# A change to a kernel

A Trainium2 kernel in raw Bass. Each change is traced through the code before it is run; then its result is given, and at the end why.

## The inputs

From the reference program:

~~~python
kernel_name = 'mk_prb_d1_jaxref_r8_d39e0a'
_drawn_inputs = setup_inputs
def setup_inputs(seed: int=0):
    np.random.seed(seed)
    _w = jnp.asarray
    def _L0_attn_setup():
        import jax, jax.numpy as jnp
        import numpy as np
        NUM_BUCKETS = 63
        def _rp_bucket(N):
            rel = jnp.arange(N)[None, :] - jnp.arange(N)[:, None]
            half = NUM_BUCKETS // 2
            return (jnp.clip(rel, -half, half) + half).astype(jnp.int32)
        key = jax.random.key(seed)
        ks = jax.random.split(key, 7)
        B, N, C, H = (4, 128, 128, 16)
        hd = C // H
        g = lambda k, shp, sc: jax.random.normal(k, shp, jnp.float32) * sc
        return {'x': g(ks[0], (B, N, C), 1.0), 'w_qkv': g(ks[1], (3 * C, C), C ** (-0.5)), 'w_proj': g(ks[2], (C, C), C ** (-0.5)), 'b_proj': jnp.zeros((C,), jnp.float32), 'rpe_q_table': g(ks[3], (H, hd, NUM_BUCKETS), 0.02), 'rpe_k_table': g(ks[4], (H, hd, NUM_BUCKETS), 0.02), 'rpe_v_table': g(ks[5], (H, NUM_BUCKETS, hd), 0.02)}
    _L0_attn_in = _L0_attn_setup()
    def _L0_ffn_setup():
        import jax, jax.numpy as jnp
        import numpy as np
        E = 64
        K = 6
        CAP = 64
        ROUTE_SCALE = 1.0
        key = jax.random.key(seed)
        ks = jax.random.split(key, 9)
        B, S, D, I = (2, 128, 128, 88)
        SI = 2 * I
        s = 0.02
        return {'x': jax.random.normal(ks[0], (B, S, D), jnp.float32), 'gate_w': jax.random.normal(ks[1], (E, D), jnp.float32) * s, 'gate_b': jnp.zeros((E,), jnp.float32), 'w1': jax.random.normal(ks[2], (E, I, D), jnp.float32) * s, 'w2': jax.random.normal(ks[3], (E, D, I), jnp.float32) * s, 'w3': jax.random.normal(ks[4], (E, I, D), jnp.float32) * s, 'ws1': jax.random.normal(ks[5], (SI, D), jnp.float32) * s, 'ws2': jax.random.normal(ks[6], (D, SI), jnp.float32) * s, 'ws3': jax.random.normal(ks[7], (SI, D), jnp.float32) * s}
    _L0_ffn_in = _L0_ffn_setup()
    _d = {'L0_attn_x': _L0_attn_in['x'], 'L0_attn_w_qkv': _L0_attn_in['w_qkv'], 'L0_attn_w_proj': _L0_attn_in['w_proj'], 'L0_attn_b_proj': _L0_attn_in['b_proj'], 'L0_attn_rpe_q_table': _L0_attn_in['rpe_q_table'], 'L0_attn_rpe_k_table': _L0_attn_in['rpe_k_table'], 'L0_attn_rpe_v_table': _L0_attn_in['rpe_v_table'], 'L0_ffn_gate_w': _L0_ffn_in['gate_w'], 'L0_ffn_gate_b': _L0_ffn_in['gate_b'], 'L0_ffn_w1': _L0_ffn_in['w1'], 'L0_ffn_w2': _L0_ffn_in['w2'], 'L0_ffn_w3': _L0_ffn_in['w3'], 'L0_ffn_ws1': _L0_ffn_in['ws1'], 'L0_ffn_ws2': _L0_ffn_in['ws2'], 'L0_ffn_ws3': _L0_ffn_in['ws3']}
    _x0 = _d['L0_attn_x']
    _d['L0_attn_x'] = jax.random.normal(jax.random.fold_in(jax.random.key(seed), 1), (4, 1024, 128), dtype=_x0.dtype)
    del _x0
    return _d
def setup_inputs(seed=0):
    import zlib
    import numpy as np
    out = dict(_drawn_inputs(seed))
    spreads = {'L0_attn_b_proj': (0.0, 0.367), 'L0_ffn_gate_b': (0.0, 0.8)}
    factors = {'L0_attn_rpe_q_table': 39.96,
     'L0_attn_rpe_k_table': 64.0,
     'L0_attn_rpe_v_table': 16.493,
     'L0_ffn_gate_w': 8.0,
     'L0_ffn_w1': 8.0,
     'L0_ffn_w2': 8.0,
     'L0_ffn_w3': 8.0,
     'L0_ffn_ws1': 8.0,
     'L0_ffn_ws2': 8.0,
     'L0_ffn_ws3': 8.0}
    for name, (base, spread) in spreads.items():
        noise = np.random.default_rng([zlib.crc32(name.encode()), seed]).standard_normal(out[name].shape)
        drawn = base * np.exp(spread * noise) if base else spread * noise
        out[name] = jnp.asarray(drawn.astype(out[name].dtype))
    for name, factor in factors.items():
        out[name] = (out[name] * factor).astype(out[name].dtype)
    return out
~~~

## The kernel

This version passes the check below. Parts that the changes do not touch are left out, as marked.

~~~python
from contextlib import ExitStack
import concourse.bass as bass
from concourse import mybir
F32 = mybir.dt.float32
BF16 = mybir.dt.bfloat16
I32 = mybir.dt.int32
ALU = mybir.AluOpType
ACT = mybir.ActivationFunctionType
AX = mybir.AxisListType
P = 128
COMBOS = 6
K_PART = [0, 0, 1, 1, 0, 2]
Q_PART = [0, 1, 0, 1, 2, 0]
TILE = 32
WIN = 3 * TILE
SPAN = 6 * TILE
# ... lines 17 to 27 stand in the diff
BLOCK = 1024
PER_HEAD = 1007
# ... lines 30 to 32 left out
LAG = 6
RING = 5
BIG = 1.0e30
def wait(eng, sem, value):
    if not isinstance(value, int) or value > 0:
        eng.wait_ge(sem, value)
def span(lo, hi, half):
    lo, hi = max(lo, 512 * half), min(hi, 512 * half + 512)
    return (lo, hi) if lo < hi else None
# ... lines 42 to 50 left out
def program(nc, x, wqkvg, w_proj, b_proj, rk_far, rq_far, rk_dist, rq_dist, rv_rows, rv_far,
            gate_b, w13, w2, ws1, ws3, ws2, ident_c, tri_c, kconst_c, vmask_c, slot_c, out):
    B, N, C = x.shape
    T = B * N
    NB = T // P
    G = T // 512
    H = 16
    HD = C // H
    HEADS = B * H
    NJ = N // P
    E = gate_b.shape[1]
    I = w13.shape[3]
# ... lines 63 to 65 left out
    CAP = 64
# ... lines 67 to 69 left out
    with ctx:
        def sb(name, shape, dt=F32):
            return ctx.enter_context(nc.sbuf_tensor(name, shape, dt))
        def sem(name):
            return ctx.enter_context(nc.semaphore(name))
        def dram(name, shape, dt=F32):
            return nc.dram_tensor(name, shape, dt, kind="Internal").ap()
        q_stack = dram("q_stack", [H * HD, COMBOS, T], BF16)
        k_stack = dram("k_stack", [H * HD, COMBOS, T], BF16)
        q_far = dram("q_far", [H, 6, T], BF16)
        k_far = dram("k_far", [H, 6, T], BF16)
        zero_d = dram("zero_d", [3, N], BF16)
        tab_stack = dram("tab_stack", [H * HD, COMBOS, 2, P], BF16)
        dq_d = dram("dq_d", [P, DROW])
        toe_d = dram("toe_d", [H, REACH, HD])
        aj_d = dram("aj_d", [2, 3, P, N], BF16)
# ... lines 86 to 88 left out
        X = sb("X", [P, NB, C])
        XNA = sb("XNA", [P, NB, C])
        VR = sb("VR", [P, B, NJ, H, HD])
        TV = sb("TV", [P, H, VARS, HD])
# ... lines 93 to 107 stand in the diff
        ysel = sb("ysel", [P, 4, HD])
        ymask = sb("ymask", [P, 4])
        Oev = sb("Oev", [P, 2, 256])
        mx = sb("mx", [TILE, 3, TILE])
        mparts = sb("mparts", [TILE, 3, TILE], BF16)
        rden = sb("rden", [P, 4, 2])
        ident = sb("ident", [P, P])
# ... lines 115 to 122 left out
        KT = sb("KT", [P, CAP + T // 8])
# ... lines 124 to 157 left out
        QP.append(QP1)
        KP.append(KP1)
        CP.append(CP1)
        KF, fz = cut(PT, fz, [P, 512])
        EX, fz = cut(PT, fz, [P, 2, 512])
        Z, fz = cut(PT, fz, [P, 1024])
# ... lines 164 to 172 stand in the diff
        ws1_s, at = cut(WTf, at, [P, 2 * I])
        ws3_s, at = cut(WTf, at, [P, 2 * I])
        ws2_s, at = cut(WTf, at, [P, 2, C])
        bp_s, at = cut(WTf, at, [P, C])
        cqk, at = cut(WTf, at, [P, 2, 2 * H])
        st6, at = cut(WTf, at, [P, NB, 6])
        mean, at = cut(WTf, at, [P, NB])
# ... lines 180 to 215 left out
        PS = ctx.enter_context(nc.psum_tensor("PS", [P, 8, 512], F32))
# ... lines 217 to 220 left out
        psum_zeroed, pads_set = sem("psum_zeroed"), sem("pads_set")
# ... lines 222 to 225 left out
        xt_psum, xt_ready, qk_psum, qf_ready, kf_ready = (
            sem("xt_psum"), sem("xt_ready"), sem("qk_psum"), sem("qf_ready"), sem("kf_ready"))
# ... lines 228 to 240 left out
        stack_in = [sem(f"stack_in{r}") for r in range(RING)]
        keys_in = [sem(f"keys_in{r}") for r in range(RING)]
        wt_in = [sem(f"wt_in{r}") for r in range(3)]
        s1_ready, s1_read, s2_ready, s2_read = (
            sem("s1_ready"), sem("s1_read"), sem("s2_ready"), sem("s2_read"))
        top_ready, top_psum, top_read, mparts_ready, mrow_in = (
            sem("top_ready"), sem("top_psum"), sem("top_read"), sem("mparts_ready"), sem("mrow_in"))
        dq_psum, dq_copied, dq_out, dq_in = sem("dq_psum"), sem("dq_copied"), sem("dq_out"), sem("dq_in")
        aj_psum, aj_high, aj_copied, aj_mid, aj_parts, aj_out = (
            sem("aj_psum"), sem("aj_high"), sem("aj_copied"), sem("aj_mid"), sem("aj_parts"), sem("aj_out"))
# ... lines 251 to 277 left out
        def after(g, count, n=1):
# ... lines 279 to 293 left out
        def place(h):
            pair, r = divmod(h, 2 * H)
# ... lines 296 to 303 stand in the diff
        ROWS_OUT = 16 * (G + 4)
        block = ctx.enter_context(nc.Block())
        @block.sync
        def _(sp):
            def parts_out(dst, src, part, sem_):
                for n in range(0, COMBOS, 2):
# ... lines 310 to 313 left out
                    sp.dma_start(dst[:, n:n + 2, :], view).then_inc(sem_, 16)
            xv = x.rearrange("b (j p) c -> p (b j) c", p=P)
            for g in range(4):
                n = NB // 4
                sp.dma_start(X[:, n * g:n * g + n, :], xv[:, n * g:n * g + n, :]).then_inc(x_in, 16)
            for dst, src in ((tres[:, 0, :], rk_dist), (tres[:, 1, :], rq_dist), (ident[:, :], ident_c)):
                sp.dma_start(dst, src).then_inc(tabs_in, 16)
            for dst, src in ((wq_s, wqkvg), (ws1_s, ws1), (ws3_s, ws3), (wp[:, :], w_proj),
                             (cqk[:, 0, :], rk_far), (cqk[:, 1, :], rq_far)):
                sp.dma_start(dst, src).then_inc(w_in, 16)
            sp.dma_start(ws2_s[0:I], ws2.rearrange("c i d -> i c d")).then_inc(w_in, 16)
            sp.dma_start(rvr_s, rv_rows.rearrange("m h d -> m (h d)")).then_inc(w_in, 16)
            sp.dma_start(rev_s, rows(ident_c, 3, [[1, P], [1, P]])).then_inc(w_in, 16)
# ... lines 327 to 336 left out
            sp.dma_start(toe_d[:, 0:edge, :].rearrange("h m d -> h (m d)"), Z[0:H, 0:edge * HD]).then_inc(toe_out, 16)
            sp.dma_start(rows(toe_d, (edge + DIST) * HD, [[8 * HD, edge // 8], [REACH * HD, H], [1, 8 * HD]]),
                         dq_e[0:edge // 8, :].rearrange("p (h x) -> p h x", h=H)).then_inc(toe_out, 16)
            sp.dma_start(toe_d[:, edge:edge + DIST, :].rearrange("h m d -> m h d"),
                         Ym[0:DIST, 0:C].rearrange("p (h d) -> p h d", h=H)).then_inc(toe_out, 16)
            sp.dma_start(dq_d[:, 0:64], Z[:, 0:64]).then_inc(zeros_out, 16)
            sp.dma_start(dq_d[:, 64 + N:DROW], Z[:, 0:DROW - 64 - N]).then_inc(zeros_out, 16)
            sp.dma_start(zero_d, Z[0:3, 0:N // 2].bitcast(BF16)).then_inc(zeros_out, 16)
            def stores(g, p, k2):
                tok = bass.ds(g * 512, 512)
# ... lines 347 to 351 left out
                for m in range(2):
                    sp.dma_start(q_far[:, 3 * m:3 * m + 3, tok], CP[p][16 * m:16 * m + 16, :, :]).then_inc(stacks_out[p], 16)
                    sp.dma_start(k_far[:, 3 * m:3 * m + 3, tok], CP[p][32 + 16 * m:48 + 16 * m, :, :]).then_inc(stacks_out[p], 16)
            for g in range(G):
                stores(g, g % 2, g // 2)
            sp.wait_ge(zeros_out, ZEROS)
            for p in range(2):
# ... lines 359 to 384 stand in the diff
                if on(-1) and fresh(h - 1):
                    wait(sp, y_psum, h - 1)
                    own = toe_d[bass.ds(place(h - 1)[1], 1), 0:SPAN, :].rearrange("a v d -> a (v d)")
                    sp.dma_start(TOE[:, :, :].rearrange("p a b -> p (a b)"),
                                 rows(own, own.offset, [[HD, P], [1, SPAN * HD]])).then_inc(toe_in, 16)
                if on(3):
                    sp.wait_ge(dq_out, 16 * (h + 4))
                    wait(sp, aj_parts, 2 * h + 6)
# ... lines 393 to 401 stand in the diff
                if on(2):
# ... lines 403 to 411 stand in the diff
                    load_results((h - hm + 3) // 6)
                if 0 <= h < (T + P) // (2 * (C + E)):
# ... lines 414 to 424 left out
                                 LG[:, QB * q:QB * q + QB, :]).then_inc(rows_out, 16)
                if on(3):
# ... lines 427 to 433 stand in the diff
                    load_w13(sp, {13: 1, 16: 2}[h])
                    load_w2(sp, {13: 1, 16: 2}[h])
# ... lines 436 to 444 left out
                if on(4):
                    sp.wait_ge(dq_copied, h + 5)
                    wait(sp, dq_in, 16 * (h + 4))
                    sp.dma_start(dq_d[:, 64:64 + N], dq_e[:, :]).then_inc(dq_out, 16)
# ... lines 449 to 467 left out
            for r in range(RING):
                sp.wait_ge(stack_in[r], QUERIES * len(range(r, HEADS, RING)))
                sp.wait_ge(keys_in[r], KEYS * len(range(r, HEADS, RING)))
            sp.wait_ge(dq_out, 16 * HEADS)
            ov = out.rearrange("b (j p) c -> p (b j) c", p=P)
            for g in range(G):
                sp.wait_ge(pj_add, g + 1)
                sp.dma_start(ov[:, g * 4:g * 4 + 4, :], X[:, g * 4:g * 4 + 4, :]).then_inc(stored, 16)
            sp.wait_ge(stored, 16 * G)
        @block.gpsimd
# ... lines 478 to 484 stand in the diff
                pool.memset(Vst[:, J, :, :, :], 1.0)
            pool.memset(zcol[:, :], 0.0).then_inc(zcol_set, 1)
            pool.sem_inc(pads_set, 1)
# ... lines 488 to 490 left out
            def group(g, p, k2):
# ... lines 492 to 498 left out
                pool.tensor_tensor(KP[p][:, 2, :], KR, zero_row, ALU.add).then_inc(k_cut, 1)
                pool.wait_ge(c_half, g + 1)
                gstep(pool.tensor_tensor(CR[0:64, :], CR[0:64, :], CP[p][0:64, 1, :], ALU.subtract), 4)
                pool.tensor_tensor(CP[p][0:64, 2, :], CR[0:64, :], zero_row[0:64, :], ALU.add).then_inc(c_cut, 1)
# ... lines 503 to 513 left out
            def combine(n, half):
                pool.wait_ge(y_in[n // 8], 16)
                wait(pool, acc_added, 16 * (2 * n + half))
# ... lines 517 to 520 left out
            def window(h, part):
                pool.wait_ge(s2_read, SLOTS * h + 8 * part + 8)
# ... lines 523 to 526 left out
                pool.tensor_copy(WP[:, 4 * part:4 * part + 4, :], src).then_inc(win_in[part], 1)
            def iteration(i, c, peeled):
# ... lines 529 to 533 left out
                if 0 <= h - 1 < HEADS:
                    window(h - 1, 1)
                if 0 <= h + 3 < HEADS:
# ... lines 537 to 543 stand in the diff
                        pool.tensor_tensor(low[:, 1], r1, low[:, 0], ALU.subtract).then_inc(aj_parts, 1)
                if 0 <= h - (hm - SETS + 1) < SETS - 1:
# ... lines 546 to 557 left out
                if m == tiles + 1:
                    pool.wait_ge(acc_in, 64)
                    for g in range(G):
                        pool.tensor_tensor(X[:, 4 * g:4 * g + 4, :], X[:, 4 * g:4 * g + 4, :], Y[:, 4 * g:4 * g + 4, :],
                                           ALU.add).then_inc(y_added, 1)
# ... lines 563 to 573 left out
        def _(pe):
            def mm(o, l, r, start=True, stop=True):
                return pe.matmul(o, l, r, start=start, stop=stop, skip_group_check=True)
# ... lines 577 to 595 left out
            def group(g, p, k2):
                XTp = XT[:, p, :]
                pe.wait_ge(xt_ready, g + 1)
                wait(pe, cf_ready, g)
                mm(PS[:, 1, :], wq_s[:, 0:C], XTp).then_inc(qk_psum, 1)
                wait(pe, vg_copied, g)
                for q in range(4):
                    ins = mm(PS[:, 3 + q // 2, (q % 2) * 192:(q % 2) * 192 + 192], XT[:, p, q * P:(q + 1) * P],
                             wq_s[:, 2 * C:3 * C + E], start=q % 2 == 0)
# ... lines 605 to 611 stand in the diff
                pe.wait_ge(kf_ready, g + 1)
                mm(PS[0:I, 2, :], ws3_s[:, I:2 * I], XTp).then_inc(sh_psum, 1)
# ... lines 614 to 616 left out
                mm(PS[0:32, 1, :], cqk[:, 0, :], QF)
                mm(PS[32:64, 1, :], cqk[:, 1, :], KF).then_inc(c_psum, 1)
# ... lines 619 to 630 left out
            def keys_by_expert(q):
                pe.wait_ge(key_ready, q + 1)
                for a in range(4):
                    ins = pe.transpose(PS[:, 7, a * P:(a + 1) * P], RB[:, 2 * a:2 * a + 2, :].rearrange("p a e -> p (a e)"), ident[:, :])
                ins.then_inc(key_psum, 1)
            def lists_by_slot():
                pe.wait_ge(lists_ready, 1)
                for k in range(2):
# ... lines 639 to 688 stand in the diff
                if J == 0:
                    pe.wait_ge(v_ready, h + 1)
                    wait(pe, o_copied, h - 1)
                own = []
# ... lines 693 to 710 left out
            def near(h):
                own = [[(8 + 8 * q + a, 0) for a in range(8)] for q in range(4)]
# ... lines 713 to 726 left out
            def project(groups, heads):
# ... lines 728 to 733 left out
                pe.wait_ge(s2_read, SLOTS * HEADS)
# ... lines 735 to 743 left out
            def iteration(i, c, peeled):
                h = 4 * i + c
                on = lambda n: (not peeled) or 0 <= c + n < HEADS
                q_r, j_r = routing(h)
                for s in range(SLOTS):
# ... lines 749 to 752 left out
                        lists_by_slot()
                    if s == 4 and h == LISTS + 1:
# ... lines 755 to 762 stand in the diff
                        pe.transpose(PS[0:TILE, 6, 0:P], top[:, :], ident[:, :]).then_inc(top_psum, 1)
                    if s == 11 and on(4):
                        r = (h + 4) % RING
                        pe.wait_ge(stack_in[r], QUERIES * ((h + 4) // RING + 1))
                        misc_free(h, (top_read, h + 1), (on_ready, h - 1), (aj_copied, h + 4, 2))
# ... lines 768 to 777 stand in the diff
                        for a in range(2):
                            ins = pe.transpose(MISC[:, a * P:a * P + P], Oev[:, c % 2, a * P:a * P + P], ident[:, :])
                        ins.then_inc(fin_psum, 1)
                    if s == 5 and on(3):
                        r = (h + 3) % RING
                        misc_free(h, (top_read, h + 1), (dq_copied, h + 4))
                        pe.wait_ge(dq_in, 16 * (h + 4))
                        pe.wait_ge(keys_in[r], KEYS * ((h + 3) // RING + 1))
# ... lines 786 to 798 stand in the diff
                        misc_free(h, (top_read, h + 1), (on_ready, h - 1), (aj_copied, h + 4, 2), (dq_copied, h + 5))
                        pe.wait_ge(toe_in, 16 * sum(fresh(k) for k in range(h)))
                        for part in range(2):
                            pe.wait_ge(win_in[part], h)
# ... lines 803 to 823 left out
            pe.wait_ge(s1_read, SLOTS * (hm + 1))
            pe.wait_ge(s2_read, SLOTS * hm - LAG)
# ... lines 826 to 832 left out
            def hidden(e):
# ... lines 834 to 837 left out
                for m in range(4):
                    for w in range(2):
                        half, a = m // 2, m % 2
# ... lines 841 to 847 left out
            for e in range(QUADS):
# ... lines 849 to 857 left out
                for m in range(4):
                    half, a = m // 2, m % 2
# ... lines 860 to 867 left out
        def _(act):
# ... lines 869 to 874 left out
            def group(g, p, k2):
                act.wait_ge(qk_psum, 2 * g + 1)
# ... lines 877 to 910 left out
            def exps(i, c, u):
                h = 4 * i + c
                act.wait_ge(s2_ready, SLOTS * h + u + 1)
                J, half = u // 2, u % 2
                if isinstance(h, int) and h == 0 and u == 0:
                    act.wait_ge(pt_free, 1)
                if half == 0:
                    wait(act, pv_done, NJ * (h - 1) + J + 1)
                    wait(act, win_in[J // 4], h)
                act.activation(PT[:, TILE + N * J + 512 * half:TILE + N * J + 512 * half + 512],
                               PS[:, 2 + u % 2, :], ACT.Exp).then_inc(s2_read, 1)
            def project(groups):
                for g in groups:
                    act.wait_ge(pj_T, g + 1)
                    wait(act, pj_y, g - 1)
                    act.activation(CT[:, g % 2, :].rearrange("p (t q x) -> p q t x", q=4, x=TILE),
                                   PS[:, g % 2, :].rearrange("p (q t x) -> p q t x", q=4, x=TILE), ACT.Copy).then_inc(pj_Tc, 1)
            def iteration(i, c, peeled):
                h = 4 * i + c
                on = lambda n: (not peeled) or 0 <= c + n < HEADS
                for s in range(SLOTS):
# ... lines 932 to 937 left out
                    if s in (5, 6) and on(3):
                        part = s - 5
                        act.wait_ge(aj_psum, 2 * h + 7 + part)
# ... lines 941 to 985 left out
        def _(dve):
            n = [0]
            def step(ins):
# ... lines 989 to 995 stand in the diff
            ins.then_inc(bn_done, 1)
            dve.wait_ge(bn_done, 1)
            step(dve.tensor_copy(tmpn[:, 0, :], st6[:, :, 1]))
            step(dve.tensor_tensor(mean, tmpn[:, 0, :], st6[:, :, 4], ALU.add))
# ... lines 1000 to 1015 left out
            def shared_add(g):
                dve.wait_ge(z_psum, g + 1)
                dve.tensor_tensor(X[:, bass.ds(g * 4, 4), :], X[:, bass.ds(g * 4, 4), :],
                                  PS[:, 0, :].rearrange("p (q c) -> p q c", q=4), ALU.add).then_inc(z_added, 1)
# ... lines 1020 to 1064 left out
            dve.tensor_copy(identb[:, :], ident[:, :])
            step(dve.tensor_tensor(cqk[:, :, H:2 * H], cqk[:, :, H:2 * H], cqk[:, :, 0:H], ALU.subtract))
            dve.tensor_scalar(cqk[:, 1, :], cqk[:, 1, :], SC, None, ALU.mult).then_inc(cqk_scaled, 1)
            dve.wait_ge(tv_psum, 1)
            step(dve.tensor_copy(TV[:, :, :, :].rearrange("p h v d -> p v h d"),
# ... lines 1070 to 1075 stand in the diff
                ins = dve.tensor_scalar(tcol[:, blk:blk + 1], pcol, float(T - P * blk - P + 1), None, ALU.add)
            step(ins)
            step(dve.tensor_scalar(pcol, pcol, -1.0, float(P - 1), ALU.mult, ALU.add))
            dve.memset(KT[:, 0:CAP], 0.0)
            dve.memset(exb[:, :, :], 0.0).then_inc(exb_zeroed, 1)
            dve.tensor_reduce(ysel[:, :, :], ident[:, :].rearrange("p (q x d) -> p q d x", q=4, x=4), AX.X, ALU.add)
# ... lines 1082 to 1097 left out
            def route(q, j, s):
# ... lines 1099 to 1125 left out
                if s in (5, 10, 12, 15) and 3 <= j:
                    r, replace = divmod(4 * (j - 3) + (5, 10, 12, 15).index(s), 2)
                    first = lists[:, 8 * r:8 * r + 8]
# ... lines 1129 to 1138 left out
            def merge(r):
                if r == 0:
                    dve.wait_ge(halves_in, 2)
                both = KT[0:E, 0:2 * CAP]
                first = slots[:, 8 * r:8 * r + 8]
# ... lines 1144 to 1148 left out
            def tokens(part):
                key, tok, empty, dump = (tok_f[:, k, :] for k in range(4))
                if part == 0:
                    dve.wait_ge(lists_psum, 1)
                    dve.tensor_copy(key, PS[:, 7, 0:tiles]).then_inc(tok_read, 1)
# ... lines 1154 to 1171 left out
            def project(groups):
                dve.wait_ge(y_added, G)
                for g in groups:
                    dve.wait_ge(pj_y, g + 1)
                    dve.tensor_tensor(X[:, g * 4:g * 4 + 4, :], X[:, g * 4:g * 4 + 4, :],
                                      PS[:, 2 + g % 2, :].rearrange("p (a c) -> p a c", a=4), ALU.add).then_inc(pj_add, 1)
            dve.sem_inc(psum_zeroed, 1)
            def iteration(i, c, peeled):
                h = 4 * i + c
                on = lambda m: (not peeled) or 0 <= c + m < HEADS
                for s in range(SLOTS):
                    if projected(h if peeled else -1, s):
                        project(projected(h, s))
                    if s == 0 and on(0):
                        dve.wait_ge(s1_read, SLOTS * h + SLOTS)
                        wait(dve, top_psum, h)
                        dve.tensor_reduce(top[:, :], tops[:, h % 2, :, :].rearrange("p j c -> p c j"), AX.X, ALU.max).then_inc(top_ready, 1)
                    if on(1):
                        dve.wait_ge(s1_ready, SLOTS * (h + 1) + s + 1)
                        dve.tensor_reduce(tops[:, (h + 1) % 2, s // 2, 16 * (s % 2):16 * (s % 2) + 16],
                                          PS[:, s % 2, :].rearrange("p (c i) -> p c i", i=TILE), AX.X, ALU.max,
                                          apply_transpose=True).then_inc(s1_read, 1)
                    if s == 1 and on(0):
                        def hstep(ins, m):
# ... lines 1196 to 1202 stand in the diff
                        hstep(dve.tensor_copy(mparts[:, 0, :], mx[:, 0, :]), 1)
                        hstep(dve.tensor_tensor(mx[:, 1, :], mx[:, 0, :], mparts[:, 0, :], ALU.subtract), 2)
                        hstep(dve.tensor_copy(mparts[:, 1, :], mx[:, 1, :]), 3)
                        hstep(dve.tensor_tensor(mx[:, 2, :], mx[:, 1, :], mparts[:, 1, :], ALU.subtract), 4)
                        dve.tensor_copy(mparts[:, 2, :], mx[:, 2, :]).then_inc(mparts_ready, 1)
                    if s == 4 and on(0):
                        wait(dve, pv_done, NJ * (h - 1))
                        b, kind = place(h)
                        v = VR[:, b, :, kind, :]
                        t = TV[:, bass.ds(kind, 1), :, :].rearrange("p h v d -> p (h v) d")
                        dve.tensor_tensor(Vst[:, c % 2, :, :, 0:HD], v.unsqueeze(2).broadcast_to([P, NJ, VARS, HD]),
                                          t.unsqueeze(1).broadcast_to([P, NJ, VARS, HD]), ALU.add).then_inc(v_ready, 1)
                    if s == 9 and on(-2):
                        hh = h - 2
                        dve.wait_ge(fin_psum, h)
                        o = MISC[:, 0:256].rearrange("p (a q e) -> p q a e", a=2, q=4)
                        dve.reciprocal(rden[:, :, :], o[:, :, :, HD]).then_inc(rden_ready, 1)
                        dve.wait_ge(rden_ready, h - 1)
                        b, kind = place(hh)
                        dst = VR[:, b, :, kind, :].rearrange("p (q a) d -> p q a d", a=2)
                        dve.tensor_tensor(dst, o[:, :, :, 0:HD], rden[:, :, :].unsqueeze(3).broadcast_to([P, 4, 2, HD]),
                                          ALU.mult).then_inc(on_ready, 1)
                    if s in (6, 7) and on(3):
# ... lines 1226 to 1232 stand in the diff
                        dve.wait_ge(y_psum, h)
                        wait(dve, rel_done, h - 1)
                        dve.tensor_tensor(Ym[:, :].rearrange("p (t a x) -> p a t x", t=NJ, x=4),
                                          PS[:, 6, 0:256].rearrange("p (a t x) -> p a t x", t=NJ, x=4),
                                          ymask[:, :].unsqueeze(1).unsqueeze(1).broadcast_to([P, 8, NJ, 4]),
# ... lines 1238 to 1245 left out
                if c == -1:
# ... lines 1247 to 1251 left out
                    dve.memset(PT[:, TILE + NJ * N:], 0.0).then_inc(pt_free, 1)
# ... lines 1253 to 1280 left out
def kernel(**inputs):
# ... lines 1282 to 1285 left out
    H, HD, NBK = a["attn_rpe_q_table"].shape
    C = H * HD
    E, D = a["ffn_gate_w"].shape
    I = a["ffn_w1"].shape[1]
# ... lines 1290 to 1302 left out
    for v in range(8):
        for s in range(4):
            k = value_kind(v, s)
            if k is not None:
                vmask[k, v, TILE * s:TILE * s + TILE] = 1
    kc = np.zeros((9, 2, 1024), f32)
    kc[0:6, 0] = 1
    kc[0:3, 1] = 1
    kc[6:9, 1] = 1
    kc = kc[:ROW_K - ROW_M]
    arrays = {
        "x": a["attn_x"],
        "wqkvg": np.concatenate([wqkv.T, a["ffn_gate_w"].T], axis=1),
        "w_proj": a["attn_w_proj"].T,
        "b_proj": a["attn_b_proj"].reshape(1, C),
# ... lines 1318 to 1337 left out
    for name, v in arrays.items():
        v = np.ascontiguousarray(v)
        feed[f"in_{name}"] = v
        args.append(nc.dram_tensor(f"in_{name}", v.shape, mybir.dt.from_np(v.dtype), kind="ExternalInput").ap())
# ... lines 1342 to 1345 left out
~~~

## The check

Each version is built for the chip and then run in the instruction-level simulator with its race detector on. The run must end, and the outputs must be finite and agree with the reference within bounds. A version can fail by a data race, a semaphore race, a deadlock, NaN or inf, wrong values, a read of memory that it has not written, or a refusal by the build. The simulator fills memory that was never written with NaN and refuses most reads of bytes that still belong to an earlier tile. The race detector takes semaphore waits and drains, with what follows from them, as order. Queue order serves between TensorE's matmuls and transposes, except in the row-tile case below; on another engine it does not order a compute instruction's write after an earlier compute instruction's read, whatever the distance. It also counts as data races, when nothing orders them, two engines on one PSUM bank and 32-partition quadrant, reads included; two matmuls from different row tiles of one tiling mode into one bank and quadrant; and two Pool instructions in which different Q7 cores both read or both write the same 16 partitions, the cores being counted from each operand's start partition. A wait on an engine's compute instruction covers its earlier compute instructions. Most reads of SBUF or PSUM bytes last written under another tensor's name are refused, padding included.

## Change 1, to the kernel above

~~~diff
--- before.py
+++ after.py
@@ -17,11 +17,11 @@
 REACH = SPAN + P - 1
 VARS = 2
 DIST = 4 * TILE - 1
-ROW_M = 64
-ROW_L = 73
-ROW_K = 73
-ROWS = 79
-FAR = ROWS - ROW_M
+ROW_M = 48
+ROW_L = 57
+ROW_K = 57
+ROWS = 63
+HALF = 64
 LOW = DIST - 1
 DROW = 1024 + 128
 SLOTS = 16
@@ -93,15 +93,16 @@
         PT = sb("PT", [P, TILE + NJ * N + TILE])
         tops = sb("tops", [P, 2, NJ, TILE])
         top = sb("top", [P, TILE])
-        Qs = sb("Qs", [ROWS, RING, N], BF16)
-        Ks = sb("Ks", [ROWS, RING, N], BF16)
-        tab = sb("tab", [ROWS, RING, 2, P], BF16)
-        WT = sb("WT", [P, 3, 2 * N])
+        Qs = sb("Qs", [P, RING, N], BF16)
+        Ks = sb("Ks", [P, RING, N // 2], BF16)
+        tab = sb("tab", [P, RING, 3, P], BF16)
+        WT = sb("WT", [P, 3 * 6 * N // 4])
         Vst = sb("Vst", [P, 2, NJ, VARS, 9])
         dq_e = sb("dq_e", [P, N])
         dq_s = sb("dq_s", [P, N])
         ajp = sb("ajp", [P, 3, NJ, P], BF16)
         eye3 = sb("eye3", [P, TILE], BF16)
+        eye64 = sb("eye64", [P, HALF], BF16)
         WP = sb("WP", [P, NJ, SPAN])
         TOE = sb("TOE", [P, SPAN, HD])
         Ym = sb("Ym", [P, 256])
@@ -164,9 +165,9 @@
         XT, fz = cut(PT, fz, [P, 2, 512])
         QF, fz = cut(PT, fz, [P, 512])
         assert fz <= TILE + NJ * N
-        WTf = WT[:, :, :].rearrange("p a b -> p (a b)")
+        WTf = WT[:, :]
         CT = WTf[:, 2 * N:3 * N].rearrange("p (a n) -> p a n", a=2)
-        WTb = WTf.bitcast(BF16).rearrange("p (r s j n) -> p r s j n", r=3, s=4, j=NJ)
+        WTb = WTf.bitcast(BF16).rearrange("p (r s j n) -> p r s j n", r=3, s=6, j=NJ // 2)
         at = 0
         HG, at = cut(WTf, at, [P, 2, 512])
         wq_s, at = cut(WTf, at, [P, 3 * C + E])
@@ -296,8 +297,10 @@
             return 2 * pair + r % 2, r // 2
         def rows(t, offset, pattern):
             return bass.AP(t.tensor, offset, pattern)
-        QUERIES = 16 * 4
-        KEYS = 16 * 3
+        QUERIES = 16 * 9
+        KEYS = 16 * 6
+        WINDOWS = 16 * 8
+        MAXIMA = 16 * 6
         STORES = 16 * (3 + 3 + 4)
         ZEROS = 16 * 3
         ACC_ZEROS = 16 * ((T + P) // (2 * (C + E)))
@@ -359,26 +362,41 @@
                 sp.wait_ge(stacks_out[p], STORES * (G // 2))
             sp.wait_ge(tabs_out, 96)
             sp.wait_ge(toe_out, 48)
-            sp.wait_ge(pads_set, 2)
+            sp.wait_ge(pads_set, 1)
             sp.wait_ge(psum_zeroed, 1)
             def load_queries(h):
                 (b, hh), r = place(h), h % RING
                 tok = slice(b * N, b * N + N)
-                sp.dma_start(Qs[0:48, r, :], q_stack[hh * HD:hh * HD + HD, :, tok].rearrange("d n t -> (d n) t")).then_inc(stack_in[r], 16)
-                sp.dma_start(tab[0:48, r, :, :],
-                             tab_stack[hh * HD:hh * HD + HD, :, :, :].rearrange("d n v p -> (d n) v p")).then_inc(stack_in[r], 16)
-                sp.dma_start(Qs[ROW_M:ROW_M + 3, r, :], zero_d).then_inc(stack_in[r], 16)
-                sp.dma_start(Qs[ROW_M + 6:ROW_M + 12, r, :], q_far[hh, :, tok]).then_inc(stack_in[r], 16)
+                for side in range(2):
+                    top_row = HALF * side
+                    sp.dma_start(Qs[top_row:top_row + 48, r, :],
+                                 q_stack[hh * HD:hh * HD + HD, :, tok].rearrange("d n t -> (d n) t")).then_inc(stack_in[r], 16)
+                    sp.dma_start(Qs[top_row + ROW_M:top_row + ROW_M + 3, r, :], zero_d).then_inc(stack_in[r], 16)
+                    sp.dma_start(Qs[top_row + ROW_M + 6:top_row + ROW_M + 12, r, :], q_far[hh, :, tok]).then_inc(stack_in[r], 16)
+                for v, row, m in ((0, 0, 0), (1, 0, 1), (1, HALF, 2)):
+                    sp.dma_start(tab[row:row + 48, r, m, :],
+                                 tab_stack[hh * HD:hh * HD + HD, :, v, :].rearrange("d n p -> (d n) p")).then_inc(stack_in[r], 16)
             def load_keys(h):
                 (b, hh), r = place(h), h % RING
                 tok = slice(b * N, b * N + N)
-                sp.dma_start(Ks[0:48, r, :], k_stack[hh * HD:hh * HD + HD, :, tok].rearrange("d n t -> (d n) t")).then_inc(keys_in[r], 16)
-                for m, row in ((0, ROW_M + 3), (1, ROW_M + 12)):
-                    sp.dma_start(Ks[row:row + 3, r, :], k_far[hh, 3 * m:3 * m + 3, tok]).then_inc(keys_in[r], 16)
+                by_side = lambda a: a.rearrange("n (g s y) -> s n g y", g=2, s=2)
+                for side in range(2):
+                    own = lambda row, n: Ks[HALF * side + row:HALF * side + row + n, r, :].rearrange("n (g y) -> n g y", g=2)
+                    sp.dma_start(own(0, 48), by_side(k_stack[hh * HD:hh * HD + HD, :, tok].rearrange("d n t -> (d n) t"))[side]
+                                 ).then_inc(keys_in[r], 16)
+                    for m, row in ((0, ROW_M + 3), (1, ROW_M + 12)):
+                        sp.dma_start(own(row, 3), by_side(k_far[hh, 3 * m:3 * m + 3, tok])[side]).then_inc(keys_in[r], 16)
             def load_results(n):
                 sp.dma_start(Y[:, 8 * n:8 * n + 8, :], yb_d[n * 1024:(n + 1) * 1024, :].rearrange("(a p) c -> p a c", p=P)).then_inc(y_in[n], 16)
-            def shear(p, part):
-                return rows(aj_d, (3 * p + part) * P * N + TILE - 1, [[N - 1, TILE], [TILE * N, 4], [1, N]])
+            def shear(p, part, side, s, count):
+                return rows(aj_d, (3 * p + part) * P * N + s * TILE * N + side * (N // 2) + TILE - 1,
+                            [[N - 1, TILE], [TILE * N, count], [1, N // 2]])
+            def load_windows(t):
+                for side in range(2):
+                    for row, planes, part, s in ((0, (0, 4), 0, 0), (TILE, (0, 4), 1, 0), (0, (4, 6), 2, 0), (TILE, (4, 6), 2, 2)):
+                        row += HALF * side
+                        sp.dma_start(WTb[row:row + TILE, t % 3, planes[0]:planes[1], :, :].rearrange("p s j n -> p s (j n)"),
+                                     shear(t % 2, part, side, s, planes[1] - planes[0])).then_inc(wt_in[t % 3], 16)
             def iteration(i, c, peeled):
                 h = 4 * i + c
                 on = lambda n: (not peeled) or 0 <= c + n < HEADS
@@ -393,9 +411,11 @@
                     sp.dma_start(dq_s[:, :], rows(dq_d, 1, [[DROW + 1, P], [1, N]])).then_inc(dq_in, 16)
                 if on(0):
                     sp.wait_ge(mparts_ready, h + 1)
-                    for n in range(3):
-                        sp.dma_start(Qs[ROW_M + n:ROW_M + n + 1, h % RING, :].rearrange("p (c j) -> p c j", j=TILE),
-                                     mparts[:, n, :]).then_inc(mrow_in, 16)
+                    for side in range(2):
+                        for n in range(3):
+                            row = HALF * side + ROW_M + n
+                            sp.dma_start(Qs[row:row + 1, h % RING, :].rearrange("p (c j) -> p c j", j=TILE),
+                                         mparts[:, n, :]).then_inc(mrow_in, 16)
                 if on(4):
                     wait(sp, s2_ready, SLOTS * h)
                     load_queries(h + 4)
@@ -403,9 +423,7 @@
                     t = h + 2
                     sp.wait_ge(aj_out, 16 * (t + 1))
                     wait(sp, s2_ready, SLOTS * h)
-                    for part in range(3):
-                        sp.dma_start(WTb[TILE * part:TILE * part + TILE, t % 3, :, :, :].rearrange("p s j n -> p s (j n)"),
-                                     shear(t % 2, part)).then_inc(wt_in[t % 3], 16)
+                    load_windows(t)
                 if on(4):
                     load_keys(h + 4)
                 if h - hm in (3, 9, 15):
@@ -427,7 +445,7 @@
                     t = h + 3
                     sp.wait_ge(aj_parts, 2 * t + 2)
                     if t > 1:
-                        sp.wait_ge(wt_in[(t - 2) % 3], 48 * ((t - 2) // 3 + 1))
+                        sp.wait_ge(wt_in[(t - 2) % 3], WINDOWS * ((t - 2) // 3 + 1))
                     sp.dma_start(aj_d[t % 2].rearrange("n p x -> p n x"), ajp[:, :, :, :].rearrange("p n j d -> p n (j d)")).then_inc(aj_out, 16)
                 if h in (13, 16):
                     sp.wait_ge(rows_out, 16 * (G + 3))
@@ -478,7 +496,7 @@
         def _(pool):
             pool.memset(Z, 0.0).then_inc(zero_set, 1)
             pool.dma_start(trib, tri_c).then_inc(c_in, 16)
-            pool.memset(Ks[0:ROW_M, :, :], 0.0)
+            pool.memset(Ks[:, :, :], 1.0)
             pool.memset(Qs[:, :, :], 1.0)
             pool.memset(tab[:, :, :, :], 0.0)
             for J in range(2):
@@ -537,7 +555,7 @@
                     wait(pool, aj_out, 16 * (h + 3))
                     for part in range(2):
                         low = ajp[:, 1:3, 4 * part:4 * part + 4, 0:DIST]
-                        r1 = dq_s[:, 512 * part:512 * part + 512].rearrange("p (a n) -> p a n", n=P)[:, :, 0:DIST]
+                        r1 = dq_s[:, :].rearrange("p (a s n) -> p s a n", s=2, n=P)[:, part, :, 0:DIST]
                         pool.wait_ge(aj_copied, 2 * h + 7 + part)
                         pool.tensor_copy(low[:, 0], r1).then_inc(aj_mid, 1)
                         pool.wait_ge(aj_mid, 2 * h + 7 + part)
@@ -605,7 +623,7 @@
                 ins.then_inc(vg_psum, 1)
                 if not isinstance(g, int) or g > 0:
                     shared_out(g - 1)
-                mm(PS[:, 2, :], wq_s[:, C:2 * C], XTp).then_inc(qk_psum, 1)
+                mm(PS[:, 2, :], wq_s[:, C:2 * C], XTp.rearrange("p (a b x) -> p b a x", a=2, b=2)).then_inc(qk_psum, 1)
                 mm(PS[0:I, 5, :], ws1_s[:, 0:I], XTp)
                 mm(PS[0:I, 6, :], ws3_s[:, 0:I], XTp).then_inc(sh_psum, 1)
                 mm(PS[0:I, 7, :], ws1_s[:, I:2 * I], XTp)
@@ -639,50 +657,63 @@
                     ins = mm(PS[CAP * k:CAP * k + CAP, 7, 0:tiles], slots[tiles * k:tiles * k + tiles, :],
                              ident[tiles * k:tiles * k + tiles, tiles * k:tiles * k + tiles])
                 ins.then_inc(lists_psum, 1)
-            def bias(bank, half, J, r):
-                ins = None
+            def pieces(J, half):
+                own = [[], []]
                 for s in range(4):
-                    t = 4 * J + s
-                    w = span(TILE * (t - 1), TILE * (t + 2), half)
-                    w = w and (max(w[0], 0), min(w[1], N))
-                    if w and w[0] < w[1]:
-                        a = w[0] - TILE * (t - 1)
-                        ins = mm(PS[TILE * s:TILE * s + TILE, bank, w[0] - 512 * half:w[1] - 512 * half],
-                                 eye3[0:WIN, :], WTb[0:WIN, r, s, J, a:a + w[1] - w[0]], start=False)
-                return ins
-            def scores(bank, half, J, r, r3):
-                pieces = []
-                for s in range(4):
-                    t = 4 * J + s
-                    own = []
+                    t, n = 4 * J + s, 0
                     for kind, a, b in (("U", 0, TILE * (t - 1)), ("L", max(0, TILE * (t - 1)), N)):
                         w = span(a, b, half)
                         if w:
-                            own.append((s, kind, w))
-                    pieces.append(own)
-                ins = None
+                            own[n].append((s, ROWS if kind == "U" else ROW_L, w))
+                            n += 1
+                return own
+            def near_columns(J, half):
+                own = []
+                for s in range(4):
+                    t = 4 * J + s
+                    w = span(max(TILE * (t - 1), 0), min(TILE * (t + 2), N), half)
+                    if w:
+                        own.append((s, w, w[0] - TILE * (t - 1)))
+                return own
+            def scores(h, bank, J, half, n):
+                ins, row, r = None, HALF * (J % 2), h % RING
+                for s, k, w in pieces(J, half)[n]:
+                    key = P * (J // 2) + TILE * s
+                    ins = mm(PS[TILE * s:TILE * s + TILE, bank, w[0] - 512 * half:w[1] - 512 * half],
+                             Ks[row:row + k, r, key:key + TILE], Qs[row:row + k, r, w[0]:w[1]], start=n == 0)
+                return ins
+            def bias(h, bank, J, half, low):
+                ins, row = None, HALF * (J % 2)
+                for s, w, a in near_columns(J, half):
+                    eye = eye64[row:row + HALF, TILE * (s // 2):TILE * (s // 2) + TILE] if low else eye3[row:row + HALF, :]
+                    ins = mm(PS[TILE * s:TILE * s + TILE, bank, w[0] - 512 * half:w[1] - 512 * half], eye,
+                             WTb[row:row + HALF, h % 3, 4 + s % 2 if low else s, J // 2, a:a + w[1] - w[0]], start=False)
+                return ins
+            def units(first, second):
+                last = {}
+                if first is not None:
+                    h, u = first
+                    if u == 0:
+                        pe.wait_ge(stack_in[h % RING], QUERIES * (h // RING + 1))
+                        pe.wait_ge(keys_in[h % RING], KEYS * (h // RING + 1))
+                        pe.wait_ge(wt_in[h % 3], WINDOWS * (h // 3 + 1))
+                    wait(pe, s1_read, SLOTS * h + u - 1)
+                if second is not None:
+                    h, u = second
+                    if u == 0:
+                        pe.wait_ge(mrow_in, MAXIMA * (h + 1))
+                    wait(pe, s2_read, SLOTS * h + u - 1)
+                both = [(k, h, 2 * k + u % 2, u // 2, u % 2) for k, (h, u) in enumerate((first or (0, -1), second or (0, -1))) if u >= 0]
                 for n in range(2):
-                    for own in pieces:
-                        if n < len(own):
-                            s, kind, w = own[n]
-                            k = ROWS if kind == "U" else ROW_L
-                            ins = mm(
-                               PS[TILE * s:TILE * s + TILE, bank, w[0] - 512 * half:w[1] - 512 * half],
-                               Ks[0:k, r, P * J + TILE * s:P * J + TILE * s + TILE],
-                               Qs[0:k, r, w[0]:w[1]], start=n == 0)
-                return bias(bank, half, J, r3) or ins
-            def unit(i, c, u, which):
-                h, r = c, c % RING
-                ready, read, bank = ((s1_ready, s1_read, 0), (s2_ready, s2_read, 2))[which]
-                if which == 0 and u == 0:
-                    pe.wait_ge(stack_in[r], QUERIES * (h // RING + 1))
-                    pe.wait_ge(keys_in[r], KEYS * (h // RING + 1))
-                    pe.wait_ge(wt_in[h % 3], 48 * (h // 3 + 1))
-                if which == 1 and u == 0:
-                    pe.wait_ge(mrow_in, 48 * (h + 1))
-                wait(pe, read, SLOTS * h + u - 1)
-                J, half = u // 2, u % 2
-                scores(bank + u % 2, half, J, r, h % 3).then_inc(ready, 1)
+                    for k, *unit in both:
+                        last[k] = scores(*unit, n) or last.get(k)
+                for low in range(2):
+                    for k, *unit in both:
+                        last[k] = bias(*unit, low) or last[k]
+                if first is not None:
+                    last[0].then_inc(s1_ready, 1)
+                if second is not None:
+                    last[1].then_inc(s2_ready, 1)
             def values(i, c, J):
                 h, p = 4 * i + c, c % 2
                 pe.wait_ge(s2_read, SLOTS * h + 2 * J + 2)
@@ -755,8 +786,8 @@
                         pe.wait_ge(tok_read, 1)
                     if projected(h if peeled else -1, s):
                         project(projected(h, s), HEADS // 2)
-                    if on(1):
-                        unit(i, c + 1, s, 0)
+                    behind = (h, s - LAG) if s >= LAG else (h - 1, s + SLOTS - LAG)
+                    units((h + 1, s) if on(1) else None, behind if 0 <= behind[0] < HEADS else None)
                     if s == 1 and on(0):
                         pe.wait_ge(top_ready, h + 1)
                         misc_free(h, (dq_copied, h + 4))
@@ -768,10 +799,6 @@
                         for a in range(2):
                             ins = mm(MISC[:, 512 * a:512 * a + 512], tab[:, r, 0, :], Qs[:, r, 512 * a:512 * a + 512])
                         ins.then_inc(dq_psum, 1)
-                    if s >= LAG and on(0):
-                        unit(i, c, s - LAG, 1)
-                    if s < LAG and on(-1):
-                        unit(i, c - 1, s + SLOTS - LAG, 1)
                     if s == 9 and on(-2):
                         misc_free(h, (aj_copied, h + 4, 2), (top_read, h + 1))
                         pe.wait_ge(o_copied, h - 1)
@@ -786,13 +813,12 @@
                         for part in range(2):
                             bank = 6 + part
                             for a in range(4):
-                                J = 4 * part + a
+                                J = 2 * a + part
                                 pe.matmul(PS[:, bank, a * P:a * P + DIST], dq_s[0:DIST, J * P:(J + 1) * P],
                                           ident[0:DIST, 0:DIST], start=a == 0, stop=False, is_transpose=True,
                                           skip_group_check=True)
                             for a in range(4):
-                                J = 4 * part + a
-                                ins = mm(PS[:, bank, a * P:a * P + DIST], Ks[:, r, J * P:(J + 1) * P], tab[:, r, 1, 0:DIST],
+                                ins = mm(PS[:, bank, a * P:a * P + DIST], Ks[:, r, a * P:(a + 1) * P], tab[:, r, 1 + part, 0:DIST],
                                          start=False)
                             ins.then_inc(aj_psum, 1)
                     if s == 13 and on(-1):
@@ -989,7 +1015,6 @@
                 n[0] += 1
                 ins.then_inc(dve_step, 1)
                 dve.wait_ge(dve_step, n[0])
-            dve.memset(Ks[ROW_M:ROWS, :, :], 1.0).then_inc(pads_set, 1)
             dve.wait_ge(x_in, 64)
             for k in range(NB):
                 ins = dve.bn_stats(st6[:, k, :], X[:, k, :])
@@ -1070,6 +1095,8 @@
                                  PS[:, 6, 0:2 * P].rearrange("p (v h d) -> p v h d", v=2, h=H)))
             step(dve.tensor_reduce(rmax, ident[:, :].rearrange("p (q m) -> p m q", m=TILE), AX.X, ALU.add))
             step(dve.tensor_copy(eye3[:, :], rmax))
+            step(dve.tensor_reduce(Ym[:, 0:HALF], ident[:, :].rearrange("p (q m) -> p m q", m=HALF), AX.X, ALU.add))
+            step(dve.tensor_copy(eye64[:, :], Ym[:, 0:HALF]))
             dve.wait_ge(c_in, 16)
             step(dve.tensor_reduce(pcol, trib, AX.X, ALU.add))
             for blk in range(NB):
@@ -1196,7 +1223,7 @@
                             ins.then_inc(max_step, 1)
                             dve.wait_ge(max_step, 4 * h + m)
                         dve.wait_ge(top_psum, h + 1)
-                        wait(dve, mrow_in, 48 * h)
+                        wait(dve, mrow_in, MAXIMA * h)
                         dve.tensor_reduce(mx[:, 0, :], PS[0:TILE, 6, 0:P].rearrange("p (g j) -> p j g", g=4), AX.X, ALU.max,
                                           negate=True).then_inc(top_read, 1)
                         dve.wait_ge(top_read, h + 1)
@@ -1226,7 +1253,7 @@
                         part = s - 6
                         dve.wait_ge(aj_high, 2 * h + 7 + part)
                         src = PS[:, 6 + part, :].rearrange("p (a n) -> p a n", n=P)[:, :, 0:DIST]
-                        dst = dq_s[:, 512 * part:512 * part + 512].rearrange("p (a n) -> p a n", n=P)[:, :, 0:DIST]
+                        dst = dq_s[:, :].rearrange("p (a s n) -> p s a n", s=2, n=P)[:, part, :, 0:DIST]
                         dve.tensor_tensor(dst, src, ajp[:, 0, 4 * part:4 * part + 4, 0:DIST],
                                           ALU.subtract).then_inc(aj_copied, 1)
                     if s == 13 and on(-1):
~~~

### Trace

1. Hunks in diff order.
- Constants: `ROW_M` 64→48, `ROW_L`/`ROW_K` 57, `ROWS` 63, `HALF` 64; `FAR` gone.
- Buffers: `Qs`, `Ks` (N//2 columns) and `tab` (3 planes) on 128 partitions; `WT` [P, 4608] fp32; new `eye64`; `WTb` with 6 planes and 4 blocks.
- Counts: `QUERIES` 144, `KEYS` 96, `WINDOWS` 128, `MAXIMA` 96.
- SP: `pads_set` 1; loads for two sides; new `shear`, `load_windows`; six `mrow_in` DMAs; `aj_d` guard.
- Pool: `Ks` memset whole; `r1` strided in `dq_s`.
- PE: permuted K projection; `bias`/`scores`/`unit` become `pieces`, `near_columns`, `units`; aj blocks `J = 2 * a + part`.
- DVE: `Ks` memset removed; `eye64` built through `Ym`; `mrow_in` wait; strided `dst`.

2. Space. Bytes per partition: `Qs` stays 10240; `Ks` 10240→5120; `tab` 2560→3840; `WT` 24576→18432; `eye64` adds 128. The total falls. The scratch cuts of `WTf` that are printed add up to 1024+448+176+176+256+128+64+192+32 = 2496 of 4608 floats. Later cuts are left out, so their end is not shown.

3. `WTb`: 9216 bf16 / (3·6·4) = 128 columns, so the rearrange divides. A slot is 1536 floats. `CT` is 2048:3072, inside slot 1 (1536:3072). It was inside slot 1 before (2048:4096), so the last user of those bytes remains head 61.

4. DMA counts. `load_queries`: 2·3+3 = 9, 144. `load_keys`: 2·(1+2) = 6, 96. `load_windows`: 2·4 = 8, 128. Maxima: 6, 96. All waits use the new names: `MAXIMA * (h + 1)` on PE, `MAXIMA * h` on DVE, `WINDOWS * ((t - 2) // 3 + 1)` on SP. Each closes.

5. Is any byte read before it is written? PE reads `Qs[:, r, ...]`, `tab[:, r, ...]` and `Ks[:, r, ...]` over 128 rows. Pool memsets all three before `pool.sem_inc(pads_set, 1)`. The only other increment, DVE's, went with its memset, and SP's count fell from 2 to 1. By the check's rule SP's earlier waits on `k_cut`, which a later Pool compute instruction raises, cover Pool's memsets; SP then issues the DMAs that PE waits on. Row 63 and rows 112 to 127 hold ones in `Ks`/`Qs` and zeros in `tab`. Closed.

6. Rows of a side. Qs 48-50 hold the maxima against Ks ones; Qs 51-53 ones against `k_far` m=0; Qs 54-59 `q_far` against Ks ones; Qs 60-62 ones against Ks 60-62, `k_far` m=1. `ROW_L`=57 takes the first far triples only, `ROWS`=63 both. This is the old layout moved down by 16.

7. Key order. `XTp.rearrange("p (a b x) -> p b a x")` puts token a·256+b·128+x at b·256+a·128+x. `by_side` splits (g, s, y) with y of 256, so s=b and the column is 256g+128a+x. With J=4g+2a+b that is 128·(J//2)+x on side J%2, matching `key = P * (J // 2) + TILE * s` and `row = HALF * (J % 2)`. `k_far` comes from KF with the same order and also passes `by_side`. Whether the builder takes a 4-D moving operand beside a flat 512-column output is not shown; the counts agree at 512.

8. aj. `Ks[:, r, a*P:(a+1)*P]` holds both sides. `tab` plane 1 is nonzero only in rows 0-47, plane 2 only in 64-111, both with v=1. So `1 + part` picks J=2a+part, which the transposes and the `dq_s` views also name. `ajp` gets side-major order. The dq product uses plane 0, nonzero only in rows 0-47, so it counts once.

9. Does DVE's part 0 write hit PE's part 1 read of `dq_s`? DVE writes blocks 0, 2, 4, 6 after `aj_high`; PE part 1 reads blocks 1, 3, 5, 7. Pool's part 0 read and DVE's part 1 write are disjoint likewise. The ranges interleave but share no byte.

10. Shear. Row i of piece s starts at (32s+i)·1024 + 512·side + 31 − i. For side 1, i=0 the tail crosses into the next row, but row 127 (i=31) ends at column 1023, so it stays in the plane. Used columns reach 31+95 = 126, below `DIST` 127. Planes 0-3 carry part 0 in rows 0-31 and part 1 in rows 32-63; planes 4-5 carry part 2, s 0,1 in rows 0-31 and s 2,3 in rows 32-63. All 64 rows of all six planes are filled.

11. Bias. `eye3` (p mod 32) over 64 rows sums parts 0 and 1. `eye64` (p mod 64) with columns from 32·(s//2) selects the right half for plane 4+s%2. For t=0, w=(0,64), a=32. Correct.

12. Row tiles. K of 57 to 64 at partition 0 or 64 makes two row tiles. Can both be open in one bank × quadrant? A unit uses one J, so one row tile. Unit 0 (J=0) and unit 2 (J=1) share bank 0; unit 2 waits `s1_read` ≥ 16h+1, so DVE has read unit 0, having waited on its `s1_ready`. Head h+1's unit 0 waits 16(h+1)−1, the count after unit 14. The second stage uses banks 2, 3 with the same form. The paired units use different banks, and the Trainium skill's PSUM page restricts row tiles only within one bank. Closed.

13. Flags. J=0, half 0: s=0,1 have only an L piece, s=2,3 have U in `own[0]` and L in `own[1]`. The first piece of each quadrant starts; the second lands on cleared columns and overwrites; biases add on set bits. J=7, half 0 has no near columns, so `last[k]` stays with the scores. Increments sit on each unit's last matmul.

14. Deadlock from moving the second unit ahead of the s=1 and s=11 blocks? At s=1 the second unit is (h−1, 11), needing exps up to 9 of head h−1. Those wait on `pv_done` and `win_in` of the earlier head, not on `top_psum`. At s=6 (h, 0) needs `mrow_in`: the top transpose was issued at s=1 and SP's `dq_in` load stands ahead of the maxima. DVE's `tops` reduction at s=1 needs PE's first unit at s=1, which `units` issues behind the waits of both units. At s=11 (h, 5) needs exps up to 3; ACT's order there is partly left out, but these belong to earlier slots. No cycle is visible.

15. Ring reuse. `load_queries(h + 4)` writes slot (h−1)%5 after `s2_ready` ≥ 16h; `load_windows(h + 2)` writes slot (h−1)%3 after the same. Both cover all PE reads of head h−1.

16. `Ym[:, 0:HALF]` as scratch. SP copies `Ym[0:DIST, 0:C]` into `toe_d` during setup. If Ym's setup writer came before this reduce, the table would be spoiled or raced. That writer and SP's wait are left out. The two new `step` calls order the reduce and copy, and `psum_zeroed` comes later for `eye64`'s readers. The printed lines show no conflict, but this is not closed by them.

17. Weighing. Counts, layouts, ring waits and row-tile order all hold. The riskiest new access is the pair of row tiles writing one bank, closed by `wait(pe, s1_read, SLOTS * h + u - 1)` and its `s2_read` twin. What remains open is Ym's setup use, the end of the `WTf` cuts and the 4-D operand. The forecast is a pass.

Verdict before the run: it passes the check (chance of passing: 72 in 100).

### Result

The version passed the check.

## Why change 1 passed

A near version failed with a data race:

~~~text
RaceCondition: Single-core race (core 0)
WRITE(dq_s) without proper synchronization with prior op READ(dq_s) which is PE instruction #206, but this WRITE is only synchronized with PE instructions through #205.
Prior Instruction I-4949 :  PE Matmult out=[dt.float32@PS_set+3584:[[4096, 128], [1, 127]]] in=[dt.float32@ident_set:[[128, 127], [1, 127]], dt.float32@dq_s_set+128:[[1024, 127], [1, 128]]] start_tensor_calc=True stop_tensor_calc=False is_transpose=True tile_size=(128, 128) tile_position=(0, 0) 
[cut]
~~~

From that version to this one:

~~~diff
--- before.py
+++ after.py
@@ -20,4 +20,5 @@
 ROW_M = 48
 ROW_L = 57
+ROW_K = 57
 ROWS = 63
 HALF = 64
@@ -555,5 +556,5 @@
                     for part in range(2):
                         low = ajp[:, 1:3, 4 * part:4 * part + 4, 0:DIST]
-                        r1 = dq_s[:, 512 * part:512 * part + 512].rearrange("p (a n) -> p a n", n=P)[:, :, 0:DIST]
+                        r1 = dq_s[:, :].rearrange("p (a s n) -> p s a n", s=2, n=P)[:, part, :, 0:DIST]
                         pool.wait_ge(aj_copied, 2 * h + 7 + part)
                         pool.tensor_copy(low[:, 0], r1).then_inc(aj_mid, 1)
@@ -1253,5 +1254,5 @@
                         dve.wait_ge(aj_high, 2 * h + 7 + part)
                         src = PS[:, 6 + part, :].rearrange("p (a n) -> p a n", n=P)[:, :, 0:DIST]
-                        dst = dq_s[:, 512 * part:512 * part + 512].rearrange("p (a n) -> p a n", n=P)[:, :, 0:DIST]
+                        dst = dq_s[:, :].rearrange("p (a s n) -> p s a n", s=2, n=P)[:, part, :, 0:DIST]
                         dve.tensor_tensor(dst, src, ajp[:, 0, 4 * part:4 * part + 4, 0:DIST],
                                           ALU.subtract).then_inc(aj_copied, 1)
@@ -1336,4 +1337,5 @@
     kc[0:3, 1] = 1
     kc[6:9, 1] = 1
+    kc = kc[:ROW_K - ROW_M]
     arrays = {
         "x": a["attn_x"],
~~~

The likeliest break is the in-place rewrite of `dq_s` while the PE is still transposing it. The PE now takes `J = 2 * a + part`, so part 1 reads 128-column blocks 1, 3, 5 and 7. DVE's part 0 write follows an `aj_high` count that covers only part 0's matmuls.

It is safe because `dst` is `rearrange("p (a s n) -> p s a n", s=2, n=P)[:, part, ...]`: part 0 writes blocks 0, 2, 4 and 6, which part 0 has finished reading. Pool's `r1` uses the same view, so it reads back what DVE wrote.

The near version kept `512 * part:512 * part + 512`, so part 0 wrote blocks 0 to 3. The message names a PE transpose reading `dq_s_set+128`, block 1, into `PS_set+3584`. As 3584 / 512 = 7, that is bank 7, part 1 with a=0. The write was synchronised only through #205, one instruction before this read, #206; the writer is likely the DVE part 0 subtraction.

The deciding rule, a write ordered after earlier reads by another engine, comes from the message and the stated check. In the kernel before the change, `J = 4 * part + a` matched the contiguous halves.

On a chip. No chip run of this version is shown, and a pass in the simulator leaves that open.

The trace in hindsight. Step 9 decided it, with the right block sets on both sides, though step 17 named the row tiles as the riskiest access instead. Step 5 is false in "rows 112 to 127 hold ones in `Ks`/`Qs`": side 1 loads rows 64 to 126, with Qs 112-114 zeros and then maxima, Qs 118-123 `q_far`, and Ks 115-117 and 124-126 `k_far`. Only rows 63 and 127 stay unloaded in both `Ks` and `Qs`. The `tab` zeros there are right, so the products hold. The pass settles, for the build and simulator, the doubts left on unseen lines: the 4-D moving operand (step 7), ACT's order (step 14), `Ym` as scratch (step 16) and the end of the `WTf` cuts (step 2).

To carry over. When a change regroups which blocks of a buffer each pass reads, and another engine rewrites that buffer in place after each pass, list the blocks per pass for every reader and writer and check that an early write misses the blocks a later pass still reads.
